# A change to a kernel

A Trainium2 kernel in raw Bass. Each change is traced through the code before it is run; then its result is given, and at the end why.

## The inputs

From the reference program:

~~~python
kernel_name = 'mk_gnn_preln_d4_gnn_r32_57c94d'
~~~

The reference program's inputs, by name, type and shape:

~~~text
x: float32 [3125, 64]
src: int32 [50000]
dst: int32 [50000]
edge_attr_16: float32 [50000, 16]
edge_attr_3: float32 [50000, 3]
edge_weight: float32 [50000]
L0_gnn_We: float32 [16, 64]
L0_gnn_be: float32 [64]
L0_gnn_W1: float32 [64, 64]
L0_gnn_b1: float32 [64]
L0_gnn_W2: float32 [64, 64]
L0_gnn_b2: float32 [64]
L2_gnn_W_node: float32 [3, 64, 64]
L2_gnn_W_e1: float32 [3, 3, 64]
L2_gnn_b_e1: float32 [3, 64]
L2_gnn_W_e2: float32 [3, 64, 64]
L2_gnn_b_e2: float32 [3, 64]
L2_gnn_Wa1: float32 [3, 131, 64]
L2_gnn_ba1: float32 [3, 64]
L2_gnn_Wa2: float32 [3, 64, 1]
L2_gnn_ba2: float32 [3, 1]
L2_gnn_bias: float32 [3, 64]
L2_gnn_ln_g: float32 [3, 64]
L2_gnn_ln_b: float32 [3, 64]
L3_gnn_W: float32 [64, 128]
L3_gnn_bn_gamma: float32 [64]
L3_gnn_bn_beta: float32 [64]
L3_gnn_bn_mean: float32 [64]
L3_gnn_bn_var: float32 [64]
~~~

## The kernel

This version passes the check below. Parts that the changes do not touch are left out, as marked.

~~~python
from contextlib import ExitStack
import concourse.bass as bass
from concourse import mybir
F32 = mybir.dt.float32
BF16 = mybir.dt.bfloat16
F16 = mybir.dt.float16
I16 = mybir.dt.int16
I32 = mybir.dt.int32
ALU = mybir.AluOpType
ACT = mybir.ActivationFunctionType
AX_X = mybir.AxisListType.X
N, E, D = 3125, 50000, 64
LO, HI = 125, 25
EP, EJ = 125, 400
DA, DB = 16, 3
T = 416
K = 4
U = 8
CH = 4
UC = U // CH
CT = K * UC
BODY = K * U
NB = T // BODY
assert NB * BODY == T and T >= E // 128 + HI
R = 4
STEPS, ALPHA = 10, 0.1
LAYERS = 3
LN_EPS = 1e-5
C = 24
C_ATT3, C_ONE, C_W, C_KEY, C_OTHER = DA, DA + DB, DA + DB + 1, DA + DB + 2, DA + DB + 3
C2, C2_KEY, C2_OTHER = 4, 0, 1
# ... lines 32 to 34 left out
ROUND = 12582912.0
# ... lines 36 to 47 left out
assert NR + NG * GB == HI
SEGS = (BINS, HI, HI)
SEG_AT = (0, BINS, BINS + HI)
BUCKETS = sum(SEGS)
# ... lines 52 to 57 stand in the diff
               We, be, W1, b1, W2, b2,
               W_node, W_e1, b_e1, W_e2, b_e2, Wa1, ba1, Wa2, ba2, bias2, ln_g, ln_b,
               W3, bn_gamma, bn_beta, bn_mean, bn_var, out):
    with ExitStack() as ctx:
        def sb(name, shape, dt=F32):
            return ctx.enter_context(nc.sbuf_tensor(name, shape, dt))
        def sem(name):
            return ctx.enter_context(nc.semaphore(name))
# ... lines 66 to 72 left out
        iota_row_b = sb("iota_row_b", [128, 128], BF16)
# ... lines 74 to 76 left out
        ident_b = sb("ident_b", [128, 128], BF16)
        before = sb("before", [128, 128])
        ones = sb("ones", [128, 128])
# ... lines 80 to 87 stand in the diff
        stage = sb("stage", [EP, 2, SG, C])
        stage_at = sb("stage_at", [EP, 2, SG], I32)
        xs = sb("xs", [LO, HI, D])
        hs = sb("hs", [LO, HI, D])
        hs2 = sb("hs2", [LO, HI, D])
        fs = sb("fs", [LO, HI, D])
        t1 = sb("t1", [LO, HI, D])
        t2 = sb("t2", [LO, HI, D])
# ... lines 96 to 99 left out
        deg = sb("deg", [LO, 2, HI])
# ... lines 101 to 108 left out
        wz = sb("wz", [K * C, K, D])
        wt = sb("wt", [K * C, K // 2, 2 * D])
        we2 = sb("we2", [128, 2 * D])
# ... lines 112 to 118 left out
        biasr = sb("biasr", [LO, D])
# ... lines 120 to 129 left out
        arena = sb("arena", [128, WORDS])
        used = [0]
        def carve(shape, dt=F32):
            n = 1
            for d in shape[1:]:
                n *= d
            w = -(-n // 2) if dt in (BF16, F16) else n
            assert used[0] + w <= WORDS, (used[0], w)
            a = arena[0:shape[0], used[0]:used[0] + w]
            used[0] += w
            if dt != F32:
                a = a.bitcast(dt)[:, 0:n]
            if len(shape) > 2:
                names = "abcd"[:len(shape) - 1]
                a = a.rearrange(f"p ({' '.join(names)}) -> p {' '.join(names)}",
                                **{x: d for x, d in zip(names, shape[1:])})
            return a
# ... lines 147 to 164 left out
        bin_of = carve([1, T3])
        turn_of = carve([1, T3])
# ... lines 167 to 191 left out
        pay = carve([128, CH, CT, C])
# ... lines 193 to 213 stand in the diff
        kept_last = carve([128, HI, LO])
# ... lines 215 to 220 left out
        hT = carve([D, PB, 128])
# ... lines 222 to 231 stand in the diff
        ohT_ps = ps[:, 6, 128:128 + K * 64].bitcast(BF16).rearrange("p (k e) -> p k e", k=K)
# ... lines 233 to 236 left out
        dve_step = sem("dve_step")
# ... lines 238 to 240 left out
        node_ready = sem("node_ready")
        table_in = sem("table_in")
        local_ready = sem("local_ready")
        pay_in = [sem(f"pay_in{c}") for c in range(CH)]
        at_ready = sem("at_ready")
        gathered = [sem(f"gathered{u}") for u in range(U)]
        slots_free = sem("slots_free")
        acc_done = sem("acc_done")
        acc_read = sem("acc_read")
        oh_ready = sem("oh_ready")
        tr_ready = sem("tr_ready")
        payT_ready = sem("payT_ready")
# ... lines 253 to 263 stand in the diff
        hid_ready = sem("hid_ready")
        zr_ready = sem("zr_ready")
        logit_ready = sem("logit_ready")
        att_ready = sem("att_ready")
# ... lines 268 to 305 left out
        turned = sem("turned")
# ... lines 307 to 342 left out
        def of(array, v):
            return array[:, v % R]
        block = ctx.enter_context(nc.Block())
        @block.sync
        def _(sp):
            sp.dma_start(key_i[:, 1, :], dst.rearrange("(p j) -> p j", p=EP)).then_inc(loaded0, 16)
            sp.dma_start(key_i[:, 0, :], src.rearrange("(p j) -> p j", p=EP)).then_inc(loaded0, 16)
            for to, frm in loads:
                sp.dma_start(to, frm).then_inc(loaded, 16)
# ... lines 352 to 355 left out
            for to, frm in block_loads:
                sp.dma_start(to, frm).then_inc(loaded, 16)
# ... lines 358 to 367 left out
            def write_table(to, frm, n):
                sp.wait_ge(node_ready, n + 1)
                sp.dma_start(to, frm).then_inc(table_in, 16)
            def stream(ep, frm, to):
                view = frm.rearrange("(p t) c -> p t c", p=128)
                with sp.Fori(0, NB) as i:
                    m = ep * NB + i
                    for c in range(CH):
                        sp.wait_ge(slots_free, m * U + (c + 1) * UC)
                        sp.dma_start(to[:, c, :, :], view[:, bass.ds(i * BODY + c * CT, CT), :]).then_inc(pay_in[c], 16)
# ... lines 378 to 385 left out
            sp.wait_ge(acc_done, 1)
# ... lines 387 to 396 left out
            with sp.Fori(0, LAYERS) as l:
                sp.wait_ge(layer_w_free, l + 1)
                for to, frm in layer_loads(l):
                    sp.dma_start(to, frm).then_inc(layer_w, 16)
# ... lines 401 to 406 left out
            sp.wait_ge(node_ready, EP_L3 + 2)
            sp.dma_start(out.rearrange("(p h) d -> p h d", p=LO), xs[:]).then_inc(out_done, 16)
            sp.wait_ge(out_done, 16)
        @block.gpsimd
        def _(pool):
# ... lines 412 to 451 left out
            def gather(ep, p, c_other, frm, width):
                hold(pool, table_in, 16 * (ep + 1))
                with pool.Fori(0, NB) as i:
                    m = ep * NB + i
                    for c in range(CH):
                        pool.wait_ge(pay_in[c], 16 * (m + 1))
# ... lines 458 to 460 left out
                        for u in range(c * U // CH, (c + 1) * U // CH):
                            for k in range(K):
                                j = (u * K + k) % CT
                                nc.gpsimd.indirect_dma_start(
                                    rows[:, u, k, 0:width], None, frm,
                                    bass.IndirectOffsetOnAxis(ap=at[:, c, j:j + 1], axis=0)).then_inc(gathered[u], 16)
# ... lines 467 to 479 left out
        def _(v):
            done = [0]
            def link(ins):
                done[0] += 1
                ins.then_inc(dve_step, 1)
                v.wait_ge(dve_step, done[0])
# ... lines 486 to 494 left out
            def over_hi(a):
                return a.unsqueeze(1).to_broadcast([LO, HI, D])
# ... lines 497 to 537 left out
            for s in range(3):
                with v.Fori(0, SEGS[s] // Q) as i:
                    lk = steps(v, 1, i)
# ... lines 541 to 590 left out
            nc.vector.tensor_scalar(hs[:], t1[:], 0.0, None, ALU.max).then_inc(node_ready, 1)
# ... lines 592 to 598 left out
            for r in range(2):
# ... lines 600 to 605 left out
                if r == 0:
                    sums = ps[0:1, 5:7, 0:T3 // 2]
                    two = "p (b t) -> p b t"
                    link(nc.vector.tensor_scalar(bin_of.rearrange(two, b=2), sums, -1.0, None, ALU.add))
                    link(nc.vector.tensor_scalar(turn_of, bin_of, 1.0 / EV, -(0.5 - 0.5 / EV), ALU.mult, ALU.add))
                    link(nc.vector.tensor_scalar(turn_of, turn_of, ROUND, None, ALU.add))
                    link(nc.vector.tensor_scalar(turn_of, turn_of, -ROUND, None, ALU.add))
                    link(nc.vector.scalar_tensor_tensor(turn_of, turn_of, -float(EV), bin_of, ALU.mult, ALU.add))
# ... lines 614 to 622 stand in the diff
            v.wait_ge(bin_loaded, 16)
# ... lines 624 to 626 left out
            for part in range(3):
                link(nc.vector.tensor_copy(wpart, w_rest))
                ins = nc.vector.tensor_copy(scal[:, :, 2 + part], wpart)
                if part < 2:
                    ins = nc.vector.tensor_tensor(w_rest, w_rest, wpart, ALU.subtract)
# ... lines 632 to 634 left out
            with v.Fori(0, T3 // BS) as i:
                nc.vector.tensor_copy(sc, scal[:, bass.ds(i * BS, BS), :]).then_inc(dve_step, 1)
                v.wait_ge(dve_step, i * 2 + (start + 1))
                for k in range(BS):
                    v.wait_ge(built, i * BS + (k + 1))
                    for part in range(3):
                        nc.vector.tensor_scalar(lhs[:, k, part, :], iota_row_b[:], sc[:, k, 0:1], sc[:, k, 2 + part:3 + part],
                                                ALU.is_equal, ALU.mult)
                    nc.vector.tensor_scalar(rhs[:, k, :], iota_col_h[:], sc[:, k, 1:2], None, ALU.is_equal).then_inc(op_ready, 1)
# ... lines 644 to 704 stand in the diff
            with v.Fori(0, NP) as i:
                v.wait_ge(proj_done, i + 2)
                y = ps[0:LO, 2, 0:PB * D].rearrange("p (k d) -> p k d", k=PB)
                nc.vector.tensor_tensor(t1[:, bass.ds(i * PB, PB), :], y, b2r[:].unsqueeze(1).to_broadcast([LO, PB, D]),
# ... lines 709 to 712 left out
            nc.vector.tensor_scalar(inv_deg[:], deg[:], 1e-30, None, ALU.max).then_inc(sqrt_in, 1)
# ... lines 714 to 726 left out
            def next_h(n, first, count, h, h_next):
                bl = bass.ds(first, count)
                sums = ps[0:LO, 7, 0:count * 2 * D].rearrange("p (k c) -> p k c", k=count)
                v.wait_ge(turned, n + 3)
                nc.vector.tensor_tensor(t2[:, bl, :], h[:, bl, :], sums[:, :, 0:D], ALU.add).then_inc(dve_step, 1)
                v.wait_ge(dve_step, n * 2 + (start + 1))
                nc.vector.tensor_tensor(t2[:, bl, :], t2[:, bl, :], sums[:, :, D:2 * D], ALU.add).then_inc(turned_read, 1)
# ... lines 734 to 737 left out
                nc.vector.tensor_tensor(h_next[:, bl, :], t1[:, bl, :], fs[:, bl, :], ALU.add).then_inc(h_ready, 1)
            with v.Fori(0, STEPS // 2) as s2:
                for half, (h, h_next) in enumerate(((hs, hs2), (hs2, hs))):
                    with v.Fori(0, CG - 1) as c:
                        next_h((s2 * 2 + half) * CG + c, c * CB, CB, h, h_next)
                    next_h((s2 * 2 + half) * CG + (CG - 1), (CG - 1) * CB, 1, h, h_next)
            done[0] += 2 * STEPS * CG
# ... lines 745 to 750 stand in the diff
            with v.Fori(0, LAYERS) as l:
                ln = [0]
                lstart = done[0]
                def lk(ins):
                    ln[0] += 1
                    ins.then_inc(dve_step, 1)
                    v.wait_ge(dve_step, l * COUNT + (lstart + ln[0]))
# ... lines 758 to 766 left out
                with v.Fori(0, NP) as i:
                    q = (l + 1) * NP + i
                    v.wait_ge(proj_done, q + 2)
                    y = flat[0:LO, 0:PB * 256].rearrange("p (k c) -> p k c", k=PB)
                    bl = bass.ds(i * PB, PB)
                    nc.vector.tensor_tensor(tab2[:, bl, 0:D], y[:, :, 0:D], be2r[:].unsqueeze(1).to_broadcast([LO, PB, D]), ALU.add)
                    nc.vector.tensor_copy(tab2[:, bl, D:2 * D], y[:, :, D:2 * D])
# ... lines 774 to 810 stand in the diff
                lk(nc.vector.tensor_tensor(t2[:], t2[:], over_hi(lnbr[:]), ALU.add))
                lk(nc.vector.tensor_scalar(t2[:], t2[:], floor[:, 0:1], None, ALU.max))
                lk(nc.vector.tensor_tensor(hs[:], hs[:], t2[:], ALU.add))
                v.sem_inc(layer_w_free, 1)
                for _ in range(COUNT - ln[0]):
                    lk(nc.vector.memset(rstd[:, 0:1], 0.0))
# ... lines 817 to 822 left out
            v.wait_ge(sqrt_out, 6 + LAYERS)
# ... lines 824 to 832 left out
            v.wait_ge(w_mm, 2 * LAYERS + 1)
            link(nc.vector.tensor_copy(w3T[:], ps[0:D, 7, 0:2 * D]))
            v.sem_inc(hs_ready, 1)
            with v.Fori(0, NP) as i:
                v.wait_ge(proj_done, i + (LAYERS + 1) * NP + 2)
                y = flat[0:LO, 0:PB * 256].rearrange("p (k c) -> p k c", k=PB)
                bl = bass.ds(i * PB, PB)
                nc.vector.tensor_tensor(t2[:, bl, :], y[:, :, 0:D], bnr[:, 1, :].unsqueeze(1).to_broadcast([LO, PB, D]), ALU.add)
# ... lines 841 to 868 stand in the diff
                a.wait_ge(sqrt_in, n + 1)
                nc.scalar.activation(to, frm, ACT.Sqrt).then_inc(sqrt_out, 1)
# ... lines 871 to 879 left out
            nc.scalar.copy(bin_rows[:, :, C3_W], wgt).then_inc(made_rows, 1)
# ... lines 881 to 888 left out
            nc.scalar.copy(dst_f[:], key[:, 1, :]).then_inc(made_rows, 1)
            root(rstd[:], var[:], 0)
            a.wait_ge(blk_ready, 1)
            with a.Fori(0, CG) as c:
                with a.Fori(0, HI // EV) as i:
                    m = c * (HI // EV) + i
                    for g in range(EV):
# ... lines 896 to 898 left out
                        nc.scalar.activation(ev[:, g, :], ps[:, g, 0:CW], ACT.Copy,
                                             accum_out=deg_bins[:, bass.ds(m * EV + g, 1)]).then_inc(ev_ready, 1)
                        a.wait_ge(ev_ready, m * EV + (g + 1))
                        nc.scalar.copy(ps[:, g, 0:CW], zeros[:]).then_inc(bank_free, 1)
                        a.dma_start(dense[bass.ds(c, 1), :, bass.ds(i * EV + g, 1), :].rearrange("o p b w -> (o p) (b w)"),
                                    ev[:, g, :]).then_inc(ev_out[g], 16)
            def payload(m, v_, bank):
# ... lines 906 to 925 stand in the diff
                    nc.scalar.copy(st[:], hs[:, bass.ds(i * PB, PB), :]).then_inc(st_ready, 1)
                    a.wait_ge(stT_done, q + 1)
                    a.wait_ge(proj_done, q + 1)
                    tp = flat[0:D, 4 * 512:4 * 512 + PB * 128].rearrange("p (k c) -> p k c", k=PB)
                    nc.scalar.copy(hT[:, :, 0:LO], tp[:, :, 0:LO]).then_inc(hT_ready, 1)
# ... lines 931 to 938 left out
            def take(n, to, frm):
                a.wait_ge(turned, n + 1)
                nc.scalar.copy(to, frm).then_inc(oT_ready, 1)
            with a.Fori(0, STEPS) as s:
# ... lines 943 to 945 left out
                        take(s * CG + i * 2 + p, oT[:, p, :], ps[:, p, 0:CW])
# ... lines 947 to 981 stand in the diff
            nc.scalar.activation(bnc[:, 1:2], bnc[:, 1:2], ACT.Sqrt)
            nc.scalar.activation(bnr[:, 3, :], bnr[:, 3, :], ACT.Sqrt).then_inc(sqrt_out, 1)
            a.wait_ge(hs_ready, 2 + LAYERS)
            project(1 + LAYERS, False)
            def turn3(i, u, before, more):
                m = i + EP_L3 * NB
                def prepare(v_):
                    a.wait_ge(slots_free, m * U + (v_ + U - R + 1))
                    a.wait_ge(ohT_done, (i + LAYERS * NB) * U + (v_ + 1))
                    nc.scalar.copy(of(ohT, v_), ohT_ps).then_inc(ohT_ready, 1)
                if before == 0:
# ... lines 993 to 1005 stand in the diff
                return nc.tensor.matmul(to, lhsT, rhs, start=start, stop=stop, skip_group_check=True)
            pe.sem_inc(proj_done, 1)
            pe.sem_inc(turned, 2)
# ... lines 1009 to 1011 left out
            mm(ps[0:EP, 7, BUCKETS:2 * BUCKETS], ones[0:EP, 0:EP], cnt).then_inc(prefixed, 1)
# ... lines 1013 to 1026 left out
            def load4(at_, lowest, highest):
                _, values = nc.values_load_multi_w_load_instructions(at_, engines=(pe.engine,), min_val=lowest, max_val=highest)
                return values
            with pe.Fori(0, T3 // BS) as i:
                for k in range(BS):
                    if k % 4 == 0:
                        banks = load4(bank_of[0:1, bass.ds(i * BS + k, 4)], 0, (EV - 1) * 512)
                        needs = load4(need[0:1, bass.ds(i * BS + k, 4)], 1, BINS)
                    pe.wait_ge(op_ready, i * BS + (k + 1))
                    hold(pe, bank_free, needs[k % 4])
                    for part in range(3):
# ... lines 1038 to 1074 stand in the diff
                if more:
                    turn_payload(i, u + 1, 6 + (u + 1) % 2)
                pe.wait_ge(payT_ready, i * U + (u + 1))
                if before == 2:
# ... lines 1079 to 1093 stand in the diff
                hold(pe, st_ready, q + 1)
                for k in range(PB):
                    ins = nc.tensor.transpose(flat[0:D, 4 * 512 + k * 128:4 * 512 + k * 128 + LO], st[:, k, :], ident[0:LO, 0:LO])
# ... lines 1097 to 1099 left out
            with pe.Fori(0, NP) as i:
                turn_blocks(0, i)
                mm(ps[0:D, 0, :].rearrange("p (k c) -> p k c", c=128)[:, :, 0:LO], w1s[:], hT[:, 0:4, 0:LO])
                mm(ps[0:D, 1, 0:LO], w1s[:], hT[:, 4, 0:LO]).then_inc(mlp_done, 1)
# ... lines 1104 to 1111 left out
            def turn(n, frm, count):
# ... lines 1113 to 1116 left out
                ins.then_inc(turned, 1)
# ... lines 1118 to 1145 left out
            def project(ph, w, width):
                with pe.Fori(0, NP) as i:
                    turn_blocks(ph, i)
                    for k in range(PB):
                        ins = mm(flat[0:LO, k * 256:k * 256 + width], hT[:, k, 0:LO], w[:, 0:width])
                    ins.then_inc(proj_done, 1)
# ... lines 1152 to 1165 stand in the diff
                nc.tensor.transpose(ps[0:D, 7, 0:D], wn[:], ident[0:D, 0:D]).then_inc(w_mm, 1)
                hold(pe, w_prep, l + 1)
                mm(ps[0:D, 7, 128:128 + 2 * D], wnT[:], wa1[:].rearrange("p s d -> p (s d)")).then_inc(w_mm, 1)
                hold(pe, hs_ready, l + 2)
                project(l + 1, wcat, 3 * D)
# ... lines 1171 to 1177 stand in the diff
                    def hidden(v_):
                        pe.wait_ge(payT_ready, m * U + (v_ + 1))
                        for q in range(K // 2):
                            ins = mm(hid_ps[:, q, :], wt[:, q, :], of(payT, v_))
                        ins.then_inc(hid_done, 1)
                        turn_one_hots(m, v_)
                    if before == 0:
                        turn_payload(m, u, 6)
                        hidden(u)
                    pe.wait_ge(ohT_ready, n1 + 1)
# ... lines 1188 to 1205 stand in the diff
                ins = nc.tensor.transpose(ps[0:D, 7, h * D:(h + 1) * D], w3d[:, h, :], ident[0:D, 0:D])
            ins.then_inc(w_mm, 1)
            pe.wait_ge(hs_ready, LAYERS + 2)
            project(LAYERS + 1, w3T, 2 * D)
# ... lines 1210 to 1231 stand in the diff
        'L2_gnn_W_node', 'L2_gnn_W_e1', 'L2_gnn_b_e1', 'L2_gnn_W_e2', 'L2_gnn_b_e2', 'L2_gnn_Wa1', 'L2_gnn_ba1',
# ... lines 1233 to 1253 left out
~~~

## The check

Each version is built for the chip and then run in the instruction-level simulator with its race detector on. The run must end, and the outputs must be finite and agree with the reference within bounds. A version can fail by a data race, a semaphore race, a deadlock, NaN or inf, wrong values, a read of memory that it has not written, or a refusal by the build. The simulator fills memory that was never written with NaN and refuses most reads of bytes that still belong to an earlier tile.

## Change 1, to the kernel above

~~~diff
--- before.py
+++ after.py
@@ -52,6 +52,9 @@
 SEG_T = (T3, T, T)
 Q = 5
 EP_L0, EP_L2, EP_L3 = 0, 1, 1 + LAYERS
+AB, AP, MW = 7, 68, 96
+assert (AB - 1) * AP + MW <= 512 and 4 * AB >= HI and AP > D
+ACC_LAST = (HI - 1) // AB * 512 + (HI - 1) % AB * AP
 PB = 5
 NP = HI // PB
 def gnn_kernel(nc, x, src, dst, edge_attr_16, edge_attr_3, edge_weight,
@@ -80,8 +83,8 @@
         ones_b = sb("ones_b", [128, EJ], BF16)
         zeros = sb("zeros", [128, CW])
         zeros_b = sb("zeros_b", [128, 512], BF16)
-        blk = sb("blk", [1, 2, T], I32)
-        blk_id = sb("blk_id", [1, T], I32)
+        acc_at = sb("acc_at", [1, 2, T], I32)
+        tab_at = sb("tab_at", [1, 2, T], I32)
         lo_src = sb("lo_src", [EP, EJ])
         dst_f = sb("dst_f", [EP, EJ])
         pos_src = sb("pos_src", [EP, EJ], I32)
@@ -193,21 +196,18 @@
         pay2 = carve([128, CH, CT, C2])
         at = carve([128, CH, CT], I32)
         rows = carve([128, U, K, 2 * D])
-        oh = carve([128, R, K, 128], BF16)
+        oh = carve([128, R, K, 128])
+        ohb = carve([128, R, K, 128], BF16)
         ohT = carve([128, R, K, 128], BF16)
-        wb = carve([128, CH, 3, CT], BF16)
-        w_left = carve([128, CH, CT])
         payT = carve([K * C, R, 128])
         hid = carve([128, R, K // 2, 128])
         s1 = carve([128, R, 2, K, D])
         zr = carve([128, R, K, D])
         logit = carve([128, R, K])
         att = carve([128, R, K])
-        msg = carve([128, R, K, D])
-        left = carve([128, R, K, D])
-        mb = carve([128, R, 3, K, D], BF16)
+        msg = carve([128, R, K, MW])
         tab2 = carve([LO, HI, 2 * D])
-        local_b = carve([LO, 3, HI, D], BF16)
+        local_b = carve([LO, HI, 3, D], BF16)
         assert used[0] <= (CG - 1) * NR * CW + HI * LO
         used[0] = 0
         kept = carve([128, CG - 1, NR, CW])
@@ -222,10 +222,18 @@
         uT = carve([D, PB, 128])
         ps = ctx.enter_context(nc.psum_tensor("ps", [128, 8, 512], F32))
         flat = ps[:].rearrange("p b c -> p (b c)")
-        acc = flat[:, 0:HI * D]
-        acc3 = acc[0:LO, :].rearrange("p (h d) -> p h d", d=D)
+        FB = HI // AB
+        acc_full = ps[0:LO, 0:FB, 0:AB * AP].rearrange("p g (b c) -> p g b c", b=AB)
+        acc_rest = ps[0:LO, FB, 0:(HI - FB * AB) * AP].rearrange("p (b c) -> p b c", c=AP)
+        def in_full(a):
+            return a[:, 0:FB * AB].rearrange("p (g b) d -> p g b d", g=FB)
+        def in_rest(a):
+            return a[:, FB * AB:HI]
         def lin(u):
-            return ps[:, 4 + u % 2, :].rearrange("p (s k d) -> p s k d", s=2, k=K)
+            return ps[:, 4 + u % 2, 0:K * D].rearrange("p (k d) -> p k d", k=K)
+        LT = 3 * D
+        local_ps = ps[:, 4:6, 0:2 * LT].rearrange("p q (k s d) -> p q k s d", k=2, s=3)
+        edge_ps = ps[:, 4:6, 2 * LT:2 * LT + 2 * D].rearrange("p q (k d) -> p q k d", k=2)
         def payT_ps(bank):
             return ps[0:K * C, bank, 0:128]
         hid_ps = ps[:, 7, 0:256].rearrange("p (q e) -> p q e", q=K // 2)
@@ -253,11 +261,8 @@
         lin_ready = sem("lin_ready")
         sum_ready = sem("sum_ready")
         msg_ready = sem("msg_ready")
-        w_step = sem("w_step")
-        m0_ready = sem("m0_ready")
-        left_ready = sem("left_ready")
-        m1_ready = sem("m1_ready")
-        m2_ready = sem("m2_ready")
+        add_a = sem("add_a")
+        add_b = sem("add_b")
         ohT_done = sem("ohT_done")
         ohT_ready = sem("ohT_ready")
         hid_done = sem("hid_done")
@@ -614,9 +619,14 @@
                     link(nc.vector.tensor_scalar(bank_of, turn_of, 512.0, None, ALU.mult))
                     link(nc.vector.tensor_scalar(need, bin_of, 1.0, None, ALU.add))
                 else:
-                    link(nc.vector.tensor_scalar(blk[:, 1, :], ps[0:1, 5, 0:T], float(D), -float(D), ALU.mult, ALU.add))
-                    link(nc.vector.tensor_scalar(blk_id[:], ps[0:1, 5, 0:T], 3.0, float(HI * D - 3), ALU.mult, ALU.add))
-                    link(nc.vector.tensor_scalar(blk[:, 0, :], ps[0:1, 6, 0:T], float(D), -float(D), ALU.mult, ALU.add))
+                    for side, bank in ((1, 5), (0, 6)):
+                        block_of, bank_no = bin_of[:, 0:T], turn_of[:, 0:T]
+                        link(nc.vector.tensor_scalar(block_of, ps[0:1, bank, 0:T], -1.0, None, ALU.add))
+                        link(nc.vector.tensor_scalar(tab_at[:, side, :], block_of, float(3 * D), None, ALU.mult))
+                        link(nc.vector.tensor_scalar(bank_no, block_of, 1.0 / AB, -(0.5 - 0.5 / AB), ALU.mult, ALU.add))
+                        link(nc.vector.tensor_scalar(bank_no, bank_no, ROUND, None, ALU.add))
+                        link(nc.vector.tensor_scalar(bank_no, bank_no, -ROUND, float(512 - AB * AP), ALU.add, ALU.mult))
+                        link(nc.vector.scalar_tensor_tensor(acc_at[:, side, :], block_of, float(AP), bank_no, ALU.mult, ALU.add))
             link(nc.vector.tensor_scalar(bin_end[:, 0:BINS - 1], tsum[0:1, 1:BINS], float(BS), None, ALU.add))
             link(nc.vector.memset(bin_end[:, BINS - 1:BINS], T3 + BS))
             v.sem_inc(blk_ready, 1)
@@ -644,61 +654,51 @@
                 v.sem_inc(dve_step, 1)
                 v.wait_ge(op_ready, (i + 1) * BS)
             done[0] += 2 * (T3 // BS)
-            def one_hots(m, v_, p, c_key, split_weights=False):
+            def one_hots(m, v_, p, c_key, weights, turned):
                 c = v_ % U // UC
                 if v_ % UC == 0:
                     v.wait_ge(pay_in[c], 16 * (m + (v_ // U + 1)))
-                    if split_weights:
-                        w, x = p[:, c, :, C_W], (m * CH + v_ // UC) * 3
-                        nc.vector.tensor_copy(wb[:, c, 0, :], w).then_inc(w_step, 1)
-                        v.wait_ge(w_step, x + 1)
-                        nc.vector.tensor_tensor(w_left[:, c, :], w, wb[:, c, 0, :], ALU.subtract).then_inc(w_step, 1)
-                        v.wait_ge(w_step, x + 2)
-                        nc.vector.tensor_copy(wb[:, c, 1, :], w_left[:, c, :]).then_inc(w_step, 1)
-                        v.wait_ge(w_step, x + 3)
-                        nc.vector.tensor_tensor(wb[:, c, 2, :], w_left[:, c, :], wb[:, c, 1, :], ALU.subtract)
                 v.wait_ge(slots_free, m * U + (v_ + U - R + 1))
+                j0 = v_ * K % CT
+                if weights:
+                    nc.vector.tensor_copy(of(msg, v_)[:, :, D], p[:, c, j0:j0 + K, C_W])
                 for k in range(K):
-                    j = (v_ * K + k) % CT
-                    ins = nc.vector.tensor_scalar(of(oh, v_)[:, k, :], iota_row_b[:], p[:, c, j, c_key:c_key + 1], None, ALU.is_equal)
+                    key_at = p[:, c, j0 + k, c_key:c_key + 1]
+                    if turned:
+                        nc.vector.tensor_scalar(of(ohb, v_)[:, k, :], iota_row_b[:], key_at, None, ALU.is_equal)
+                    ins = nc.vector.tensor_scalar(of(oh, v_)[:, k, :], iota_row_b[:], key_at, None, ALU.is_equal)
                 ins.then_inc(oh_ready, 1)
-            def add_rows(m, v_, halves):
+            def by_two(a):
+                return a.rearrange("p (q k) d -> p q k d", q=2)
+            def add_local_rows(m, v_, n1, edge):
                 v.wait_ge(lin_ready, m * U + (v_ + 1))
                 v.wait_ge(gathered[v_ % U], 16 * K * (m + 1))
-                if halves == 2:
-                    nc.vector.tensor_tensor(of(s1, v_), lin(v_), rows[:, v_ % U].rearrange("p k (s d) -> p s k d", s=2),
-                                            ALU.add).then_inc(sum_ready, 1)
-                else:
-                    nc.vector.tensor_tensor(of(s1, v_)[:, 0], lin(v_)[:, 0], rows[:, v_ % U, :, 0:D], ALU.add).then_inc(sum_ready, 1)
-            def take_first(m, v_, relu):
-                v.wait_ge(m0_ready, m * U + (v_ + 1))
-                if relu:
-                    nc.vector.scalar_tensor_tensor(of(left, v_), of(s1, v_)[:, 0], 0.0, of(mb, v_)[:, 0], ALU.max,
-                                                   ALU.subtract).then_inc(left_ready, 1)
-                else:
-                    nc.vector.tensor_tensor(of(left, v_), of(msg, v_), of(mb, v_)[:, 0], ALU.subtract).then_inc(left_ready, 1)
-            def third_part(m, v_):
-                v.wait_ge(m1_ready, m * U + (v_ + 1))
-                nc.vector.tensor_tensor(of(mb, v_)[:, 2], of(left, v_), of(mb, v_)[:, 1], ALU.subtract).then_inc(m2_ready, 1)
+                to, at_ = (1, D) if edge else (0, 0)
+                sums = by_two(of(s1, v_)[:, to])
+                nc.vector.tensor_tensor(sums, local_ps[:, :, :, 0], by_two(rows[:, v_ % U, :, at_:at_ + D]), ALU.add).then_inc(add_a, 1)
+                if edge:
+                    nc.vector.tensor_tensor(by_two(of(s1, v_)[:, 0]), edge_ps, by_two(rows[:, v_ % U, :, 0:D]), ALU.add)
+                v.wait_ge(add_a, n1 + 1)
+                nc.vector.tensor_tensor(sums, sums, local_ps[:, :, :, 1], ALU.add).then_inc(add_b, 1)
+                v.wait_ge(add_b, n1 + 1)
+                nc.vector.tensor_tensor(sums, sums, local_ps[:, :, :, 2], ALU.add).then_inc(sum_ready, 1)
+            link(nc.vector.memset(msg, 0.0))
             def turn0(i, u, before, more):
                 if before == 0:
-                    one_hots(i, u, pay, C_KEY, True)
+                    one_hots(i, u, pay, C_KEY, True, False)
                 if more:
-                    one_hots(i, u + 1, pay, C_KEY, True)
-                if before:
-                    take_first(i, u - 1, True)
-                add_rows(i, u, 1)
-                if before:
-                    third_part(i, u - 1)
+                    one_hots(i, u + 1, pay, C_KEY, True, False)
+                v.wait_ge(lin_ready, i * U + (u + 1))
+                v.wait_ge(gathered[u], 16 * K * (i + 1))
+                nc.vector.tensor_tensor(of(s1, u)[:, 0], lin(u), rows[:, u, :, 0:D], ALU.add).then_inc(sum_ready, 1)
             over_units(v, turn0)
-            take_first(NB - 1, U - 1, True)
-            third_part(NB - 1, U - 1)
             v.wait_ge(acc_done, 1)
             v.wait_ge(bank_free, EV + BINS)
             nc.vector.tensor_reduce(deg[:, 0, :], deg_bins[0:LO, :].rearrange("p (c h) -> p h c", c=CG), AX_X, ALU.add)
-            nc.vector.tensor_reduce(deg[:, 1, :], flat[0:LO, HI * D:HI * D + 3 * HI].rearrange("p (h s) -> p h s", s=3),
-                                    AX_X, ALU.add)
-            nc.vector.tensor_tensor(hs[:], hs[:], acc3, ALU.add).then_inc(acc_read, 1)
+            nc.vector.tensor_copy(deg[:, 1, 0:FB * AB].rearrange("p (g b) -> p g b", g=FB), acc_full[:, :, :, D])
+            nc.vector.tensor_copy(deg[:, 1, FB * AB:HI], acc_rest[:, :, D])
+            nc.vector.tensor_tensor(in_full(hs), in_full(hs), acc_full[:, :, :, 0:D], ALU.add)
+            nc.vector.tensor_tensor(in_rest(hs), in_rest(hs), acc_rest[:, :, 0:D], ALU.add).then_inc(acc_read, 1)
             v.wait_ge(acc_read, 1)
             v.sem_inc(hs_ready, 1)
             link(nc.vector.tensor_scalar(deg[:], deg[:], 1.0, None, ALU.add))
@@ -745,6 +745,7 @@
             v.wait_ge(h_ready, CG * (STEPS + 1))
             link(nc.vector.tensor_tensor(t1[:], t2[:], over_d(last_in[:]), ALU.mult))
             link(nc.vector.tensor_tensor(xs[:], xs[:], t1[:], ALU.add))
+            link(nc.vector.memset(msg, 0.0))
             layer_norm(link, xs[:], t1[:], t2[:], 3)
             link(nc.vector.tensor_scalar(hs[:], t1[:], 0.0, None, ALU.max))
             COUNT = 16 + LN_LINKS
@@ -774,37 +775,38 @@
                     nc.vector.tensor_copy(t1[:, bl, :], y[:, :, 2 * D:3 * D]).then_inc(proj_read, 1)
                 v.wait_ge(proj_read, (l + 2) * NP + 1)
                 v.sem_inc(node_ready, 1)
-                lk(nc.vector.tensor_copy(local_b[:, 0], t1[:]))
-                lk(nc.vector.tensor_tensor(t1[:], t1[:], local_b[:, 0], ALU.subtract))
-                lk(nc.vector.tensor_copy(local_b[:, 1], t1[:]))
-                lk(nc.vector.tensor_tensor(t1[:], t1[:], local_b[:, 1], ALU.subtract))
-                lk(nc.vector.tensor_copy(local_b[:, 2], t1[:]))
+                lk(nc.vector.tensor_copy(local_b[:, :, 0], t1[:]))
+                lk(nc.vector.tensor_tensor(t1[:], t1[:], local_b[:, :, 0], ALU.subtract))
+                lk(nc.vector.tensor_copy(local_b[:, :, 1], t1[:]))
+                lk(nc.vector.tensor_tensor(t1[:], t1[:], local_b[:, :, 1], ALU.subtract))
+                lk(nc.vector.tensor_copy(local_b[:, :, 2], t1[:]))
                 v.sem_inc(local_ready, 1)
+                def message(m, v_, n1):
+                    v.wait_ge(att_ready, n1 + 1)
+                    nc.vector.tensor_tensor(of(msg, v_)[:, :, 0:D], of(s1, v_)[:, 0], of(att, v_).unsqueeze(2).to_broadcast([128, K, D]),
+                                            ALU.mult).then_inc(msg_ready, 1)
                 def turn2(i, u, before, more):
                     m = (l + EP_L2) * NB + i
-                    n = (l * NB + i) * U + u
+                    n1 = (l * NB + i) * U + u
                     if before == 0:
-                        one_hots(m, u, pay, C_KEY)
+                        one_hots(m, u, pay, C_KEY, False, True)
                     if more:
-                        one_hots(m, u + 1, pay, C_KEY)
-                    add_rows(m, u, 2)
+                        one_hots(m, u + 1, pay, C_KEY, False, True)
+                    add_local_rows(m, u, n1, True)
                     v.wait_ge(sum_ready, m * U + (u + 1))
                     nc.vector.scalar_tensor_tensor(of(zr, u), of(s1, u)[:, 1], 0.0, wa2r[:].unsqueeze(1).to_broadcast([128, K, D]),
                                                    ALU.max, ALU.mult).then_inc(zr_ready, 1)
                     if before:
-                        take_first(m, u - 1, False)
-                    v.wait_ge(zr_ready, n + 1)
+                        message(m, u - 1, (l * NB + i) * U + (u - 1))
+                    v.wait_ge(zr_ready, n1 + 1)
                     nc.vector.tensor_reduce(of(logit, u), of(zr, u), AX_X, ALU.add).then_inc(logit_ready, 1)
-                    if before:
-                        third_part(m, u - 1)
-                    v.wait_ge(att_ready, n + 1)
-                    nc.vector.tensor_tensor(of(msg, u), of(s1, u)[:, 0], of(att, u).unsqueeze(2).to_broadcast([128, K, D]),
-                                            ALU.mult).then_inc(msg_ready, 1)
                 over_units(v, turn2)
-                take_first((l + EP_L2) * NB + (NB - 1), U - 1, False)
-                third_part((l + EP_L2) * NB + (NB - 1), U - 1)
+                message((l + EP_L2) * NB + (NB - 1), U - 1, l * (NB * U) + (NB * U - 1))
                 v.wait_ge(acc_done, l + EP_L2 + 1)
-                nc.vector.tensor_tensor(t1[:], acc3, over_hi(biasr[:]), ALU.add).then_inc(acc_read, 1)
+                nc.vector.tensor_tensor(in_full(t1), acc_full[:, :, :, 0:D],
+                                        biasr[:].unsqueeze(1).unsqueeze(1).to_broadcast([LO, FB, AB, D]), ALU.add)
+                nc.vector.tensor_tensor(in_rest(t1), acc_rest[:, :, 0:D],
+                                        biasr[:].unsqueeze(1).to_broadcast([LO, HI - FB * AB, D]), ALU.add).then_inc(acc_read, 1)
                 v.wait_ge(acc_read, l + EP_L2 + 1)
                 layer_norm(lk, t1[:], t2[:], t1[:], l + 4)
                 lk(nc.vector.tensor_tensor(t2[:], t2[:], over_hi(lngr[:]), ALU.mult))
@@ -841,28 +843,23 @@
                 nc.vector.tensor_copy(t1[:, bl, :], y[:, :, D:2 * D]).then_inc(proj_read, 1)
             v.wait_ge(proj_read, (LAYERS + 2) * NP + 1)
             v.sem_inc(node_ready, 1)
-            link(nc.vector.tensor_copy(local_b[:, 0], t2[:]))
-            link(nc.vector.tensor_tensor(t2[:], t2[:], local_b[:, 0], ALU.subtract))
-            link(nc.vector.tensor_copy(local_b[:, 1], t2[:]))
-            link(nc.vector.tensor_tensor(t2[:], t2[:], local_b[:, 1], ALU.subtract))
-            link(nc.vector.tensor_copy(local_b[:, 2], t2[:]))
+            link(nc.vector.tensor_copy(local_b[:, :, 0], t2[:]))
+            link(nc.vector.tensor_tensor(t2[:], t2[:], local_b[:, :, 0], ALU.subtract))
+            link(nc.vector.tensor_copy(local_b[:, :, 1], t2[:]))
+            link(nc.vector.tensor_tensor(t2[:], t2[:], local_b[:, :, 1], ALU.subtract))
+            link(nc.vector.tensor_copy(local_b[:, :, 2], t2[:]))
             v.sem_inc(local_ready, 1)
             def turn3(i, u, before, more):
                 m = i + EP_L3 * NB
                 if before == 0:
-                    one_hots(m, u, pay2, C2_KEY)
+                    one_hots(m, u, pay2, C2_KEY, False, True)
                 if more:
-                    one_hots(m, u + 1, pay2, C2_KEY)
-                if before:
-                    take_first(m, u - 1, False)
-                add_rows(m, u, 1)
-                if before:
-                    third_part(m, u - 1)
+                    one_hots(m, u + 1, pay2, C2_KEY, False, True)
+                add_local_rows(m, u, (i + LAYERS * NB) * U + u, False)
             over_units(v, turn3)
-            take_first(EP_L3 * NB + NB - 1, U - 1, False)
-            third_part(EP_L3 * NB + NB - 1, U - 1)
             v.wait_ge(acc_done, EP_L3 + 1)
-            nc.vector.tensor_tensor(xs[:], xs[:], acc3, ALU.add).then_inc(node_ready, 1)
+            nc.vector.tensor_tensor(in_full(xs), in_full(xs), acc_full[:, :, :, 0:D], ALU.add)
+            nc.vector.tensor_tensor(in_rest(xs), in_rest(xs), acc_rest[:, :, 0:D], ALU.add).then_inc(node_ready, 1)
         @block.scalar
         def _(a):
             def root(to, frm, n):
@@ -906,20 +903,14 @@
                 a.wait_ge(slots_free, m * U + (v_ + U - R + 1))
                 a.wait_ge(tr_ready, m * U + (v_ + 1))
                 nc.scalar.copy(of(payT, v_), payT_ps(bank)).then_inc(payT_ready, 1)
-            def second_part(m, v_):
-                a.wait_ge(left_ready, m * U + (v_ + 1))
-                nc.scalar.copy(of(mb, v_)[:, 1], of(left, v_)).then_inc(m1_ready, 1)
             def turn0(i, u, before, more):
                 if before == 0:
                     payload(i, u, 6 + u % 2)
                 if more:
                     payload(i, u + 1, 6 + (u + 1) % 2)
-                if before:
-                    second_part(i, u - 1)
                 a.wait_ge(sum_ready, i * U + (u + 1))
-                nc.scalar.activation(of(mb, u)[:, 0], of(s1, u)[:, 0], ACT.Relu).then_inc(m0_ready, 1)
+                nc.scalar.activation(of(msg, u)[:, :, 0:D], of(s1, u)[:, 0], ACT.Relu).then_inc(msg_ready, 1)
             over_units(a, turn0)
-            second_part(NB - 1, U - 1)
             def project(ph, mlp):
                 with a.Fori(0, NP) as i:
                     q = i + ph * NP
@@ -947,35 +938,26 @@
                 a.wait_ge(group_done, s + 1)
                 take(s * CG + (CG - 1), oT_last, ps[:, 2, 0:LO])
             root(rstd[:], var[:], 3)
-            def first_part(n1, v_):
-                a.wait_ge(msg_ready, n1 + 1)
-                nc.scalar.copy(of(mb, v_)[:, 0], of(msg, v_)).then_inc(m0_ready, 1)
             with a.Fori(0, LAYERS) as l:
                 a.wait_ge(hs_ready, l + 2)
                 project(l + 1, False)
                 def turn2(i, u, before, more):
                     m = (l + EP_L2) * NB + i
-                    def prepare(v_, turn_before):
+                    def prepare(v_):
                         payload(m, v_, 6)
-                        if turn_before:
-                            second_part(m, u - 1)
                         n1 = (l * NB + i) * U + v_
                         a.wait_ge(hid_done, n1 + 1)
                         nc.scalar.activation(of(hid, v_), hid_ps, ACT.Relu).then_inc(hid_ready, 1)
                         a.wait_ge(ohT_done, n1 + 1)
                         nc.scalar.copy(of(ohT, v_), ohT_ps).then_inc(ohT_ready, 1)
                     if before == 0:
-                        prepare(u, False)
+                        prepare(u)
                     if more:
-                        prepare(u + 1, before > 0)
-                    else:
-                        second_part(m, u - 1)
+                        prepare(u + 1)
                     n1 = (l * NB + i) * U + u
                     a.wait_ge(logit_ready, n1 + 1)
                     nc.scalar.activation(of(att, u), of(logit, u), ACT.Sigmoid, bias=ba2c[:, 0:1]).then_inc(att_ready, 1)
-                    first_part(n1, u)
                 over_units(a, turn2)
-                second_part((l + EP_L2) * NB + (NB - 1), U - 1)
                 root(rstd[:], var[:], l + 4)
             root(rstd[:], var[:], 4 + LAYERS)
             a.wait_ge(sqrt_in, 6 + LAYERS)
@@ -993,13 +975,9 @@
                     prepare(u)
                 if more:
                     prepare(u + 1)
-                if before:
-                    second_part(m, u - 1)
                 a.wait_ge(sum_ready, m * U + (u + 1))
-                nc.scalar.activation(of(msg, u), of(s1, u)[:, 0], ACT.Silu).then_inc(msg_ready, 1)
-                first_part((i + LAYERS * NB) * U + u, u)
+                nc.scalar.activation(of(msg, u)[:, :, 0:D], of(s1, u)[:, 0], ACT.Silu).then_inc(msg_ready, 1)
             over_units(a, turn3)
-            second_part(EP_L3 * NB + NB - 1, U - 1)
         @block.tensor
         def _(pe):
             def mm(to, lhsT, rhs, start=True, stop=True):
@@ -1038,37 +1016,30 @@
                         ins = mm(flat[:, bass.ds(banks[k % 4], CW)], lhs[:, k, part, :], rhs[:, k, :], start=False, stop=False)
                     ins.then_inc(built, 1)
             pe.wait_ge(bank_free, EV + BINS)
-            def clear(ep, extra=0):
+            def clear(ep):
                 if not (isinstance(ep, int) and ep == 0):
                     pe.wait_ge(acc_read, ep)
-                for b in range(4):
-                    w = min(512, HI * D + extra - b * 512)
-                    ins = mm(ps[:, b, 0:w], zeros_b[:, 0:128], zeros_b[:, 0:w], stop=False)
+                for b in range(FB + 1):
+                    ins = mm(ps[:, b, :], zeros_b[:, 0:128], zeros_b[:], stop=False)
                 return ins
             def finish_pass():
-                mm(ps[:, 3, 0:HI * D - 3 * 512], zeros_b[:, 0:128], zeros_b[:, 0:HI * D - 3 * 512],
-                   start=False).then_inc(acc_done, 1)
-            known = {}
-            def blocks_of(key_of, i, v_):
-                if v_ not in known or known[v_][0] is not i:
-                    known[v_] = (i, load4(blk[0:1, key_of, bass.ds(i * BODY + v_ * K, K)], 0, (HI - 1) * D))
-                return known[v_][1]
+                mm(ps[:, FB, :], zeros_b[:, 0:128], zeros_b[:], start=False).then_inc(acc_done, 1)
+            def load_unit(table_, side, i, v_, highest):
+                return load4(table_[0:1, side, bass.ds(i * BODY + v_ * K, K)], 0, highest)
             def turn_payload(m, v_, bank):
                 c = v_ % U // UC
                 if v_ % UC == 0:
                     pe.wait_ge(pay_in[c], 16 * (m + (v_ // U + 1)))
                 j = v_ * K % CT
                 nc.tensor.transpose(payT_ps(bank), pay[:, c, j:j + K, :].rearrange("p k c -> p (k c)"), ident[:]).then_inc(tr_ready, 1)
-            def sum_up(m, v_, offs, degrees=None):
-                pe.wait_ge(m2_ready, m * U + (v_ + 1))
+            def sum_up(i, m, v_, side):
+                offs = load_unit(acc_at, side, i, v_, ACC_LAST)
+                pe.wait_ge(oh_ready, m * U + (v_ + 1))
+                pe.wait_ge(msg_ready, m * U + (v_ + 1))
                 for k in range(K):
-                    if degrees:
-                        mm(flat[:, bass.ds(degrees[k], 3)], of(oh, v_)[:, k, :], wb[:, v_ % U // UC, :, v_ * K % CT + k],
-                           start=False, stop=False)
-                    for part in range(3):
-                        ins = mm(acc[:, bass.ds(offs[k], D)], of(oh, v_)[:, k, :], of(mb, v_)[:, part, k, :], start=False, stop=False)
+                    ins = mm(flat[:, bass.ds(offs[k], MW)], of(oh, v_)[:, k, :], of(msg, v_)[:, k, :], start=False, stop=False)
                 ins.then_inc(slots_free, 1)
-            clear(0, 3 * HI).then_inc(slots_free, U)
+            clear(0).then_inc(slots_free, U)
             def turn0(i, u, before, more):
                 if before == 0:
                     turn_payload(i, u, 6 + u % 2)
@@ -1079,15 +1050,10 @@
                     pe.wait_ge(sum_ready, i * U + (u - 1))
                 mm(ps[:, 4 + u % 2, 0:K * D], of(payT, u), wl0[:].rearrange("p k d -> p (k d)")).then_inc(lin_ready, 1)
                 if before == 2:
-                    sum_up0(i, u - 2)
-            def sum_up0(i, v_):
-                degrees = load4(blk_id[0:1, bass.ds(i * BODY + v_ * K, K)], HI * D, HI * D + 3 * (HI - 1))
-                pe.wait_ge(oh_ready, i * U + (v_ + 1))
-                sum_up(i, v_, blocks_of(1, i, v_), degrees)
+                    sum_up(i, i, u - 2, 1)
             over_units(pe, turn0)
-            known.clear()
-            sum_up0(NB - 1, U - 2)
-            sum_up0(NB - 1, U - 1)
+            for v_ in (U - 2, U - 1):
+                sum_up(NB - 1, NB - 1, v_, 1)
             finish_pass()
             def turn_blocks(ph, i):
                 q = i + ph * NP
@@ -1152,14 +1118,14 @@
             def turn_one_hots(m, v_):
                 pe.wait_ge(oh_ready, m * U + (v_ + 1))
                 for k in range(K):
-                    ins = nc.tensor.transpose(ohT_ps[:, k, :], of(oh, v_)[:, k, :], ident_b[:])
+                    ins = nc.tensor.transpose(ohT_ps[:, k, :], of(ohb, v_)[:, k, :], ident_b[:])
                 ins.then_inc(ohT_done, 1)
-            def add_local(v_, half, offs, start):
+            def add_local(i, v_, side):
+                offs = load_unit(tab_at, side, i, v_, (HI - 1) * 3 * D)
+                table_rows = local_b.rearrange("p h s d -> p (h s d)")
                 for k in range(K):
-                    for part in range(3):
-                        table_part = local_b[:, part].rearrange("p h d -> p (h d)")
-                        ins = mm(lin(v_)[:, half, k, :], ohT[0:LO, v_ % R, k, :], table_part[:, bass.ds(offs[k], D)],
-                                 start=start and part == 0, stop=part == 2)
+                    ins = mm(ps[:, 4 + k // 2, k % 2 * LT:(k % 2 + 1) * LT], ohT[0:LO, v_ % R, k, :],
+                             table_rows[:, bass.ds(offs[k], LT)])
                 return ins
             with pe.Fori(0, LAYERS) as l:
                 hold(pe, layer_w, 16 * LW * (l + 1))
@@ -1171,7 +1137,6 @@
                 hold(pe, proj_read, (l + 2) * NP + 1)
                 clear(l + EP_L2)
                 hold(pe, local_ready, l + 1)
-                known.clear()
                 def turn2(i, u, before, more):
                     m = (l + EP_L2) * NB + i
                     n1 = (l * NB + i) * U + u
@@ -1188,18 +1153,19 @@
                     if more:
                         turn_payload(m, u + 1, 6)
                     pe.wait_ge(hid_ready, n1 + 1)
-                    pe.wait_ge(sum_ready, m * U + (u - 1))
+                    pe.wait_ge(sum_ready, m * U + u)
+                    add_local(i, u, 1)
                     for q in range(K // 2):
-                        mm(ps[:, 4 + u % 2, q * 128:(q + 1) * 128], of(hid, u)[:, q, :], we2[:])
-                    mm(ps[:, 4 + u % 2, K * D:2 * K * D], of(payT, u), wz[:].rearrange("p k d -> p (k d)"), stop=False)
-                    add_local(u, 1, blocks_of(1, i, u), False).then_inc(lin_ready, 1)
+                        mm(edge_ps[:, q].rearrange("p k d -> p (k d)"), of(hid, u)[:, q, :], we2[:])
+                        ins = mm(local_ps[:, q, :, 0, :], of(payT, u), wz[:, 2 * q:2 * q + 2, :], start=False)
+                    ins.then_inc(lin_ready, 1)
                     if more:
                         hidden(u + 1)
                     if before == 2:
-                        sum_up(m, u - 2, blocks_of(1, i, u - 2))
+                        sum_up(i, m, u - 2, 1)
                 over_units(pe, turn2)
                 for v_ in (U - 2, U - 1):
-                    sum_up((l + EP_L2) * NB + (NB - 1), v_, blocks_of(1, NB - 1, v_))
+                    sum_up(NB - 1, (l + EP_L2) * NB + (NB - 1), v_, 1)
                 finish_pass()
             pe.wait_ge(w_prep, LAYERS + 1)
             for h in range(2):
@@ -1210,22 +1176,20 @@
             pe.wait_ge(proj_read, (LAYERS + 2) * NP + 1)
             clear(EP_L3)
             pe.wait_ge(local_ready, LAYERS + 1)
-            known.clear()
             def turn3(i, u, before, more):
                 m = i + EP_L3 * NB
                 if before == 0:
                     turn_one_hots(m, u)
                 pe.wait_ge(ohT_ready, (i + LAYERS * NB) * U + (u + 1))
-                if before == 2:
-                    pe.wait_ge(sum_ready, m * U + (u - 1))
-                add_local(u, 0, blocks_of(0, i, u), True).then_inc(lin_ready, 1)
+                pe.wait_ge(sum_ready, m * U + u)
+                add_local(i, u, 0).then_inc(lin_ready, 1)
                 if more:
                     turn_one_hots(m, u + 1)
                 if before == 2:
-                    sum_up(m, u - 2, blocks_of(0, i, u - 2))
+                    sum_up(i, m, u - 2, 0)
             over_units(pe, turn3)
             for v_ in (U - 2, U - 1):
-                sum_up(EP_L3 * NB + NB - 1, v_, blocks_of(0, NB - 1, v_))
+                sum_up(NB - 1, EP_L3 * NB + NB - 1, v_, 0)
             finish_pass()
 _INS = ['x', 'src', 'dst', 'edge_attr_16', 'edge_attr_3', 'edge_weight',
         'L0_gnn_We', 'L0_gnn_be', 'L0_gnn_W1', 'L0_gnn_b1', 'L0_gnn_W2', 'L0_gnn_b2',
~~~

### Trace

1. The diff, in order.
 - Constants AB=7, AP=68, MW=96, ACC_LAST.
 - SBUF index tables `acc_at`, `tab_at` replace `blk`, `blk_id`.
 - Arena: `oh` becomes fp32, `ohb` is new, `msg` is 96 wide, `wb`, `w_left`, `left`, `mb` go, and `local_b` is reordered to [LO, HI, 3, D].
 - PSUM views: `acc_full`/`acc_rest` (banks 0-3), `lin`, `local_ps`, `edge_ps` (banks 4-5).
 - Semaphores `add_a`, `add_b` replace five.
 - VectorE: index arithmetic, `one_hots`, `add_local_rows`, two memsets of `msg`, `message`, new accumulator reads.
 - ScalarE: Relu and Silu write `msg` directly, and the part copies go.
 - TensorE: `clear` of full banks, one 96-wide matmul per block in `sum_up`, `add_local` with 192-wide rows, a new order in `turn2`.

2. Accumulator geometry. FB = 25//7 = 3. Block 0 starts at 0, block 6 at 408 and ends at 504, block 7 at 512, block 24 at 3*512+3*68 = 1740 and ends at 1836. No matmul crosses a bank. `clear` covers banks 0-3 in full, so every spill column is written. Columns 68..95 of a message land on the next block's first 28 columns, so they must be zero. The memsets supply that, and only columns 0:64 and column 64 are written afterwards.

3. Index arithmetic. `bank_no` = round(b/7 - 0.42857): b=0 gives 0, b=6 gives round(0.4286)=0, b=7 gives round(0.571)=1, b=24 gives 3. `acc_at` = 68b + 36*bank: 7 gives 512, 24 gives 1740. `tab_at` = 192b, at most 4608, and 4608+192 = 4800 = HI*3*D. Each step is linked. Both tables are written before the `blk_ready` increment.

4. Space. `oh` and `ohb` add 2048 words and `msg` 512. Removed are 48 (`wb`), 32 (`w_left`), 1024 (`left`) and 1536 (`mb`). The net is -80 words, so the arena assertion is not strained.

5. Does the first memset of `msg` meet a live reader? It follows the operand loop on VectorE, with no printed wait for TensorE to finish the last `lhs`/`rhs`. Previously the first arena write came after `pay_in`, hence after `clear(0)`. `msg` begins near word 13760 if `pay` starts its layout. Whether `lhs`, `rhs` or `ev` reach there is set by omitted lines. This stays a possible race, undecided here.

6. Second memset: it comes after `h_ready` for the last group, so TensorE has finished with the kept arrays. The assertion places the edge layout below `(CG-1)*NR*CW + HI*LO`, and `hT` is carved after `kept_last`, so `project` should leave the zeros alone.

7. Pass 0 ordering. VectorE copies the weight into column 64, then makes the one-hots and increments `oh_ready`. ScalarE writes columns 0:64 after `sum_ready` and increments `msg_ready`. `sum_up` waits for both at m*U+v_+1. Unit 4 reuses slot 0 only after `slots_free` reaches m*U+4+5; its initial U=8 makes that one completed `sum_up`, unit 0. Both operands of that matmul are fp32. `msg_ready` rises by U*NB in each of the five passes, matching the thresholds.

8. Deadlock in `turn2`? VectorE turn u runs the sums, then zr, then `message(u-1)`, which needs `att_ready` of u-1. ScalarE produced that after logit u-1, from VectorE's previous turn. TensorE `sum_up(u-2)` needs message u-2, issued in VectorE turn u-1. `add_local` needs `sum_ready` m*U+u, meaning unit u-1 summed. No cycle appears. `add_a` thresholds n1+1 continue from the layers into the last pass.

9. `add_local_rows` operands: each instruction has one PSUM input. `local_ps` uses columns 0:384 of banks 4 and 5 (two blocks of 192), `edge_ps` columns 384:512. Shapes are [128,2,2,64] throughout. The second and third additions wait for their predecessors.

10. Now the TensorE writes into bank 4 in one unit of `turn2`. `mm` has defaults `start=True, stop=True`. First `add_local(i, u, 1)` runs k=0 into 0:192 with start, then k=1 into 192:384 with start. Then, for q=0, `mm(edge_ps[:, q]..., we2[:])` writes 384:512, again with start. Then `ins = mm(local_ps[:, q, :, 0, :], of(payT, u), wz[...], start=False)` is meant to add the payload part onto columns 0:64 and 192:256.

11. Which written-bits does that last matmul find? The Trainium skill's PSUM page states that a matmul with `first_mm` clears the bits, not the data, of the whole 2 KiB bank on the quadrants written, whatever columns it writes, and that a later matmul without it overwrites where the bit is clear. The edge matmul has M=128, so it clears all four quadrants of bank 4 and sets bits only on 384:512. Columns 0:64 and 192:256 are therefore clear when the `start=False` matmul arrives, and it overwrites. Already at k=1 the bits of 0:192 were cleared. For q=1 the same happens in bank 5.

12. Does the earlier order show the same pattern? No. The two `we2` matmuls came first, then `wz` into columns 256:512 with start, then all local parts with `start=False` into exactly those columns. The last start in the bank was the one whose region was accumulated into. The new order puts a starting matmul between the local rows and their addition. `skip_group_check=True` skips the group check on these matmuls.

13. Effect. `local_ps[..., 0]` holds only payT·wz. The leading bf16 part of the local node term is lost, while the two small remainders (columns 64:192 and 256:384) survive. VectorE then forms `s1[:, 1]` = gathered row + payload + remainders. The attention hidden input misses essentially its whole local projection, for every edge in all three layers. The values stay finite, the sigmoid weights are wrong, and the layer outputs change by far more than rounding.

14. Remaining places. `turn3` has only starting local matmuls with no accumulation over them, so its data is intact. In pass 0, `lin` is one full matmul per unit. `clear` starts each accumulator bank once, and later matmuls there use `start=False`. The reads through `acc_full` and `acc_rest` follow `acc_done`.

15. Weighing. The bits fault occurs in every unit of every layer on every schedule, with no error raised. The early memset of `msg` could be a race met sooner, but depends on unseen arena offsets. The forecast is finite, wrong outputs from the lost local term in the attention branch.

Verdict before the run: it gives wrong values (chance of passing: 10 in 100).

### Result

The version failed with a data race.

~~~text
RaceCondition: Single-core race (core 0)
WRITE(arena) without proper synchronization with prior op READ(arena) which is Pool instruction #602, but this WRITE is only synchronized with Pool instructions through #513.
Prior Instruction I-606 :  PL TensorCopy out=[dt.float32@stage_set:[[384, 125], [1, 192]]] in=[dt.float32@arena_set:R[Pool_tmp_617][[35400, 125], [1, 192]]] 
Current Instruction I-2155 : DVE Memset out=[dt.float32@arena_set+13760:[[35400, 128], [1, 1536]]] mode=Const constant=0  update:S[dve_step]++1
~~~

## Trying a fix

Step 5 names the memset, not this reader: DVE I-2155 clears 1536 words at arena 13760, while Pool #602 (I-606) may still copy arena to `stage`; its synchronization reaches only #513. `pay_in[0]` likely follows that staging, so wait first. Step 11's bank-wide clearing needs each payload beside its local matmul.

~~~diff
--- before.py
+++ after.py
@@ -683,4 +683,5 @@
                 v.wait_ge(add_b, n1 + 1)
                 nc.vector.tensor_tensor(sums, sums, local_ps[:, :, :, 2], ALU.add).then_inc(sum_ready, 1)
+            v.wait_ge(pay_in[0], 16)
             link(nc.vector.memset(msg, 0.0))
             def turn0(i, u, before, more):
@@ -1126,5 +1127,7 @@
                 for k in range(K):
                     ins = mm(ps[:, 4 + k // 2, k % 2 * LT:(k % 2 + 1) * LT], ohT[0:LO, v_ % R, k, :],
-                             table_rows[:, bass.ds(offs[k], LT)])
+                             table_rows[:, bass.ds(offs[k], LT)], stop=not side)
+                    if side:
+                        ins = mm(local_ps[:, k // 2, k % 2, 0, :], of(payT, v_), wz[:, k, :], start=False)
                 return ins
             with pe.Fori(0, LAYERS) as l:
@@ -1155,9 +1158,7 @@
                     pe.wait_ge(hid_ready, n1 + 1)
                     pe.wait_ge(sum_ready, m * U + u)
-                    add_local(i, u, 1)
                     for q in range(K // 2):
                         mm(edge_ps[:, q].rearrange("p k d -> p (k d)"), of(hid, u)[:, q, :], we2[:])
-                        ins = mm(local_ps[:, q, :, 0, :], of(payT, u), wz[:, 2 * q:2 * q + 2, :], start=False)
-                    ins.then_inc(lin_ready, 1)
+                    add_local(i, u, 1).then_inc(lin_ready, 1)
                     if more:
                         hidden(u + 1)
~~~

The first payload load needs the scattered rows, so its arrival should order the memset after Pool's staging and, through `slots_free`, after `clear(0)`. `one_hots` already waits for this count, so no new deadlock is expected. Each payload addition now directly follows the local matmul that set its bits, after both edge writes. The left-out SP waits and a further hidden fault are the remaining risks. Chance of passing: 77 in 100.

The patched version passed the check.

The run confirms the three hunks together, none of them alone; the patched version was not run on a chip. The wait cures the race; that `pay_in[0]` follows Pool's staging was a guess at left-out lines. It gives up starting the memset before the first payload load has landed, and four payload matmuls replace two per unit. Step 11's clearing does not need "each payload beside its local matmul": with the edge matmuls first, starting payloads and then non-starting local matmuls would also serve.

## Why change 1 failed

The rule that decides the case is an ordering between engines that share bytes. It comes from the message and from the Trainium skill's architecture overview, which calls unsynchronised access to the same memory a real hazard. Before the change, the first edge-pass arena write printed for VectorE stood in `one_hots`, behind `v.wait_ge(pay_in[c], 16 * (m + (v_ // U + 1)))`. The new memset stood ahead of that wait. A chip could be harmed: zeros may replace rows not yet copied (not run).

The trace in hindsight. Step 5 went wrong. It asked "Does the first memset of `msg` meet a live reader?", but named only `lhs`, `rhs` and `ev`, which TensorE and ScalarE use, and closed as "undecided". It had placed the memset near word 13760 and noted that earlier writes came after `pay_in`, but drew from that wait only an order after `clear(0)` on TensorE. It never asked which other engine's reads the wait covers. The `dve_step` wait in `link` comes after the memset and counts only its own engine, and `stage` with `stage_at` hints at rows being prepared before the stream. A new arena write placed ahead of the `pay_in` wait should have ranked first.

Step 15 ranked a fault of every layer unit above it, though the memset comes before any layer.

Steps 10 to 13 hold by the Trainium skill's PSUM page: the `we2` matmul starts in the bank and clears the bits under `local_ps`. The first run stopped at the race, and the patched version reorders these matmuls, so no run showed the wrong values.

To carry over. When an initialising write is added to a buffer in reused memory, compare its position with the waits the old code made before writing there. Ask which engines' accesses to the earlier layout those waits covered, and whether anything still orders the new write after them.
